# A change to a kernel

A Trainium2 kernel in Tile. Each change is traced through the code before it is run; then its result is given, and at the end why.

## The inputs

From the reference program:

~~~python
kernel_name = 'mk_adj_preln_d2_adj_512_d5d6c1'
def setup_inputs(seed: int = 0):
    np.random.seed(seed)
    _w = jnp.asarray
    def _rec_inputs():
        import jax
        import jax.numpy as jnp
        _gk = jax.random.key(seed)
        x = -0.0002928 + 1 * jax.random.normal(jax.random.fold_in(_gk, 1), (64, 256, 512), jnp.float32)
        _w = (1.0 + jnp.arange(256, dtype=jnp.float32)) ** -0.5
        _w = _w / _w.mean()
        _pij = jnp.clip(0.0625 * _w[:, None] * _w[None, :], 0.0, 1.0)
        _a = jax.random.uniform(jax.random.fold_in(_gk, 2), (256, 256)) < _pij
        _af = _a.astype(jnp.float32)
        adj = _af
        return x, adj
    x, adj = _rec_inputs()
    def _L0_gnn_setup():
        import jax, jax.numpy as jnp
        import numpy as np
        B, N, D, H = (4, 2048, 512, 8)
        HD = D // H
        key = jax.random.key(seed)
        ks = jax.random.split(key, 10)
        x = jax.random.normal(ks[0], (B, N, D), dtype=jnp.float32)
        adj = (jax.random.uniform(ks[1], (N, N)) < 0.1).astype(jnp.float32)
        s = 1.0 / np.sqrt(D)
        Wq = jax.random.normal(ks[2], (D, D), dtype=jnp.float32) * s
        Wk = jax.random.normal(ks[3], (D, D), dtype=jnp.float32) * s
        Wv = jax.random.normal(ks[4], (D, D), dtype=jnp.float32) * s
        Wo = jax.random.normal(ks[5], (D, D), dtype=jnp.float32) * s
        bq = jnp.zeros((D,), jnp.float32)
        bk = jnp.zeros((D,), jnp.float32)
        bv = jnp.zeros((D,), jnp.float32)
        bo = jnp.zeros((D,), jnp.float32)
        return {'x': x, 'adj': adj, 'Wq': Wq, 'bq': bq, 'Wk': Wk, 'bk': bk, 'Wv': Wv, 'bv': bv, 'Wo': Wo, 'bo': bo}
    _L0_gnn_all = _L0_gnn_setup()
    _L0_gnn_in = {k: v for k, v in _L0_gnn_all.items() if k in ('Wq', 'bq', 'Wk', 'bk', 'Wv', 'bv', 'Wo', 'bo', )}
    del _L0_gnn_all
    def _L1_gnn_setup():
        import jax, jax.numpy as jnp
        import numpy as np
        ALPHA = 0.2
        key = jax.random.key(seed)
        k0, k1, k2, k3 = jax.random.split(key, 4)
        B, N, C, F = (64, 1024, 512, 512)
        x = jax.random.normal(k0, (B, N, C), dtype=jnp.float32)
        W = jax.random.normal(k1, (C, F), dtype=jnp.float32) * (1.414 / np.sqrt(C + F))
        a = jax.random.normal(k2, (2 * F, 1), dtype=jnp.float32) * (1.414 / np.sqrt(2 * F + 1))
        beta = jnp.ones((1,), dtype=jnp.float32)
        mask = (jax.random.uniform(k3, (N, N)) < 0.3).astype(jnp.float32)
        return {'x': x, 'W': W, 'a': a, 'beta': beta, 'mask': mask}
    _L1_gnn_all = _L1_gnn_setup()
    _L1_gnn_in = {k: v for k, v in _L1_gnn_all.items() if k in ('W', 'a', 'beta', )}
    del _L1_gnn_all
    return {
        "x": x,
        "adj": adj,
        "L0_gnn_Wq": _L0_gnn_in["Wq"],
        "L0_gnn_bq": _L0_gnn_in["bq"],
        "L0_gnn_Wk": _L0_gnn_in["Wk"],
        "L0_gnn_bk": _L0_gnn_in["bk"],
        "L0_gnn_Wv": _L0_gnn_in["Wv"],
        "L0_gnn_bv": _L0_gnn_in["bv"],
        "L0_gnn_Wo": _L0_gnn_in["Wo"],
        "L0_gnn_bo": _L0_gnn_in["bo"],
        "L1_gnn_W": _L1_gnn_in["W"],
        "L1_gnn_a": _L1_gnn_in["a"],
        "L1_gnn_beta": _L1_gnn_in["beta"],
    }
~~~

## The kernel

This version passes the check below. Lines that stand in the diff are not repeated here, as marked.

~~~python
from contextlib import ExitStack
import concourse.bass as bass
import concourse.tile as tile
from concourse import mybir
from concourse.masks import make_identity
from concourse._compat import with_exitstack
F32 = mybir.dt.float32
I32 = mybir.dt.int32
AF = mybir.ActivationFunctionType
ALU = mybir.AluOpType
AX = mybir.AxisListType
ENG = mybir.EngineType
PSUM = bass.MemoryType.PSUM
P = 128
EPS = 1e-5
ALPHA = 0.2
SAFE = 1.0e30
@with_exitstack
def kernel_body(ctx: ExitStack, tc: tile.TileContext, x, adj, wq, bq, wk, bk, wv, bv, wo, bo, w, a, beta, out):
    nc = tc.nc
    B, N, D = x.shape
    H = 8
    HD = D // H
    HH = HD // 2
# ... lines 25 to 47 stand in the diff
    nc.gpsimd.memset(ones, 1.0)
    mhalf = const.tile([P, NT], F32, name="mhalf")
# ... lines 50 to 91 stand in the diff
        for k in range(NT):
# ... lines 93 to 334 stand in the diff
        nc.vector.tensor_scalar(ok, acc[:, j, :], SAFE, None, ALU.is_le)
        nc.vector.tensor_reduce(bad[:, j:j + 1], ok, AX.X, ALU.min)
    nc.vector.tensor_scalar(bad, bad, -1.0, 1.0, ALU.mult, ALU.add)
    ps = bank("count")
    nc.tensor.matmul(ps[:1, :2], ones[:, :1], bad, start=True, stop=True)
    count = const.tile([1, 1], F32, name="count_f")
    nc.vector.tensor_reduce(count, ps[:1, :2], AX.X, ALU.add)
# ... lines 342 to 370 stand in the diff
                for t in range(NT):
                    nc.scalar.activation(s[:, t, :], s[:, t, :], AF.Exp, bias=nmax[:, t:t + 1],
# ... lines 373 to 396 stand in the diff
def kernel(**inputs):
    import numpy as _np
    import concourse.bacc as _bacc
    import concourse.tile as _tile
    from concourse import mybir as _mybir
    from concourse.bass_utils import run_bass_kernel_spmd as _run
    nc = _bacc.Bacc("TRN2", target_bir_lowering=False, num_devices=1)
    arrays, args = {}, []
    for name in _INS:
        a = _np.ascontiguousarray(inputs[name])
        arrays[f"in_{name}_dram"] = a
        args.append(nc.dram_tensor(f"in_{name}_dram", a.shape, _mybir.dt.from_np(a.dtype), kind="ExternalInput").ap())
    for i, (shape, dtype) in enumerate(_OUTS):
        dt = _mybir.dt.from_np(_np.dtype(dtype))
        args.append(nc.dram_tensor(f"out_{i}_dram", shape, dt, kind="ExternalOutput").ap())
    with _tile.TileContext(nc) as tc:
        kernel_body(tc, *args)
    r = _run(nc, [arrays], core_ids=[0])
    got = tuple(r.results[0][f"out_{i}_dram"] for i in range(len(_OUTS)))
    return got[0]
~~~

## The check

Each version is built for the chip and then run in the instruction-level simulator with its race detector on. The run must end, and the outputs must be finite and agree with the reference within bounds. A version can fail by a data race, a semaphore race, a deadlock, NaN or inf, wrong values, a read of memory that it has not written, or a refusal by the build. The simulator fills memory that was never written with NaN and refuses most reads of bytes that still belong to an earlier tile. Tile gives a tile its slot at its first write; tiles of one tag take their slots in the order in which the code first writes them, while other ready work may be reordered; a deadlock over slots is found when the kernel is built. The race detector takes semaphore waits and drains, with what follows from them, as order. Queue order serves between TensorE's matmuls and transposes, except in the row-tile case below; on another engine it does not order a compute instruction's write after an earlier compute instruction's read, whatever the distance. It also counts as data races, when nothing orders them, two engines on one PSUM bank and 32-partition quadrant, reads included; two matmuls from different row tiles of one tiling mode into one bank and quadrant; and two Pool instructions in which different Q7 cores both read or both write the same 16 partitions, the cores being counted from each operand's start partition. A wait on an engine's compute instruction covers its earlier compute instructions. Most reads of SBUF or PSUM bytes last written under another tensor's name are refused, padding included.

## Change 1, to the kernel above

~~~diff
--- before.py
+++ after.py
@@ -25,23 +25,29 @@
     NT = N // P
     DC = D // P
     QSCALE = 1.0 / 8.0
-    assert HD == 64 and N == 256 and D == 512
+    NP = B // 2
+    assert HD == 64 and N == 256 and D == 512 and B % 2 == 0
     const = ctx.enter_context(tc.tile_pool(name="const", bufs=1))
-    X, XN, HT, QT, KT, V, PT, PP, OT, Y, H2, SC, ATT, ET, ZT, RS = ({} for _ in range(16))
     pools = {}
     def sb(shape, tag, name, bufs=2):
         return pools["sb"].tile(shape, F32, tag=tag, name=name, bufs=bufs)
+    BUFS = {"set": 13, "qk": 9, "v": 4, "pt": 4, "y": 4, "xr": 3, "e": 2, "eT": 2, "m": 2, "c": 2, "u": 4}
+    def blk(tag, name):
+        return sb([P, 2, N], tag, name, BUFS[tag])
     def bank(name):
         return pools["ps"].tile([P, 512], F32, tag="ps", name=name, bufs=8)
-    def load(b, src):
-        X[b] = sb([P, NT, D], "x", f"x_{b}", 4)
-        nc.sync.dma_start(X[b], src)
-    def graph(t, b):
-        return t[b].rearrange("(t p) c -> p t c", p=P)
+    def two(ps):
+        return ps.rearrange("p (j n) -> p j n", j=2)
     main = ExitStack()
     pools["sb"] = main.enter_context(tc.tile_pool(name="sb", bufs=1))
     pools["ps"] = main.enter_context(tc.tile_pool(name="ps", bufs=1, space=PSUM))
-    load(0, graph(x, 0))
+    XT, A, QK, V, PT, PP, OT, XR, Y, H2, SC, ATT, ET = ({} for _ in range(13))
+    def load(p):
+        for g in (2 * p, 2 * p + 1):
+            for t in range(NT):
+                XT[g, t] = sb([P, D], "xt", f"x_{g}_{t}", 4)
+                nc.sync.dma_start(XT[g, t], x[g, t * P:(t + 1) * P, :])
+    load(0)
     ident = const.tile([P, P], F32, name="ident")
     make_identity(nc, ident)
     ones = const.tile([P, P], F32, name="ones")
@@ -50,42 +56,45 @@
     nc.gpsimd.memset(mhalf, -0.5)
     acc = const.tile([P, 2, N], F32, name="acc")
     nc.gpsimd.memset(acc, 0.0)
-    def weight(name, src):
-        t = const.tile([P, DC, D], F32, name=name)
-        nc.sync.dma_start(t, src.rearrange("(c p) f -> p c f", p=P))
-        return t
+    def rows_in_order(src):
+        return src.rearrange("(r c p) f -> r p c f", r=2, c=2)
+    def wo_rows(src):
+        return src.rearrange("(q i s d) f -> q i d s f", q=2, i=4, s=2, d=HH)
+    def weight(name, src, permuted=False):
+        raw = const.tile([P, 3, 2, N], F32, name=f"{name}_b")
+        b12 = blk("set", f"{name}_b12")
+        tt = const.tile([P, 4, 2, N], F32, name=f"{name}_t")
+        for dst, r, f in ((raw[:, 0], 0, 0), (raw[:, 1], 1, 0), (b12, 0, 1), (raw[:, 2], 1, 1)):
+            if permuted:
+                for i in range(4):
+                    nc.sync.dma_start(dst[i * HH:(i + 1) * HH], wo_rows(src)[r, i, :, :, f * N:(f + 1) * N])
+            else:
+                nc.sync.dma_start(dst, rows_in_order(src)[r, :, :, f * N:(f + 1) * N])
+        b11, b21, b22 = (raw[:, i] for i in range(3))
+        t1, t2, t3, t4 = (tt[:, i] for i in range(4))
+        nc.vector.tensor_tensor(t1, b12, b11, ALU.subtract)
+        nc.vector.tensor_tensor(t2, b22, t1, ALU.subtract)
+        nc.vector.tensor_tensor(t3, b12, b22, ALU.subtract)
+        nc.vector.tensor_tensor(t4, b21, t2, ALU.subtract)
+        return {1: b11, 2: b21, 3: b22, 4: t4, 5: t1, 6: t2, 7: t3}, b12
     def column(name, src):
         t = const.tile([P, DC], F32, name=name)
         with nc.allow_non_contiguous_dma(reason="a bias, once"):
             nc.sync.dma_start(t, src.rearrange("(c p) -> p c", p=P))
         return t
-    def row(name, src):
-        t = const.tile([P, src.shape[0]], F32, name=name)
-        nc.sync.dma_start(t, src.partition_broadcast(P))
-        return t
-    wq_sb = weight("wq", wq)
-    wk_sb = weight("wk", wk)
+    WQ, _ = weight("wq", wq)
+    WK, _ = weight("wk", wk)
     bq_sb = column("bq", bq)
     bk_sb = column("bk", bk)
     adj_sb = const.tile([P, NT, N], F32, name="adj_sb")
     nc.sync.dma_start(adj_sb, adj.rearrange("(t p) k -> p t k", p=P))
-    wv_sb = weight("wv", wv)
-    bv_sb = row("bv", bv)
-    bo_sb = row("bo", bo)
-    if B > 1:
-        load(1, graph(x, 1))
-    wo_sb = const.tile([P, DC, D], F32, name="wo")
-    wo_v = wo.rearrange("(q i s d) f -> i d q s f", q=2, i=4, s=2, d=HH)
-    for i in range(4):
-        for q in range(2):
-            nc.sync.dma_start(wo_sb[i * HH:(i + 1) * HH, 2 * q:2 * q + 2, :], wo_v[i, :, q])
-    w_sb = weight("w", w)
-    beta_sb = row("beta", beta)
-    betai = const.tile([P, P], F32, name="betai")
+    WV, _ = weight("wv", wv)
+    betai = const.tile([P, 3 * P], F32, name="betai")
     war = const.tile([P, 2, D], F32, name="war")
     maskT = const.tile([P, NT, N], F32, name="maskT")
+    bo2 = const.tile([P, D], F32, name="bo2")
     def masks():
-        m = sb([P, NT, N], "e", "mask")
+        m = blk("e", "mask")
         nc.vector.tensor_scalar(m, adj_sb, -1.0, 1.0, ALU.mult, ALU.add)
         nc.scalar.activation(m, m, AF.Exp, scale=-1.0e9)
         ps = bank("maskt")
@@ -93,242 +102,398 @@
             for t in range(NT):
                 nc.tensor.transpose(ps[:, k * N + t * P:k * N + (t + 1) * P], m[:, t, k * P:(k + 1) * P], ident)
         nc.vector.tensor_copy(maskT, ps)
+    def along(ps, cols):
+        for c, col in enumerate(cols):
+            dg = sb([P, P], "dg", "dg")
+            nc.gpsimd.tensor_scalar(dg, ident, col, 1.0, ALU.mult, ALU.mult)
+            nc.tensor.matmul(ps[:, c * P:(c + 1) * P], ones, dg, start=True, stop=True)
+    def project_b():
+        WO, b12 = weight("wo", wo, True)
+        nc.sync.dma_start(bo2, bo.partition_broadcast(P))
+        bvc = sb([P, DC], "bvc", "bvc", 1)
+        with nc.allow_non_contiguous_dma(reason="a bias, once"):
+            bv_v = bv.rearrange("(q i s d) -> i d q s", q=2, i=4, s=2, d=HH)
+            for i in range(4):
+                for q in range(2):
+                    nc.sync.dma_start(bvc[i * HH:(i + 1) * HH, 2 * q:2 * q + 2], bv_v[i, :, q, :])
+        ps = bank("pbo")
+        for c in range(DC):
+            cb = sb([P, P], "dg", f"bvb_{c}")
+            nc.vector.tensor_scalar(cb, ones, bvc[:, c:c + 1], None, ALU.mult)
+            for f in range(2):
+                b = ((WO[1], b12), (WO[2], WO[3]))[c // 2][f]
+                nc.tensor.matmul(ps[:, f * N:(f + 1) * N], cb, b[:, c % 2, :], start=(c == 0 and f == 0),
+                                 stop=(c == DC - 1), skip_group_check=True)
+        nc.vector.tensor_tensor(bo2, bo2, ps, ALU.add)
+        return WO
     def project_a():
-        nc.vector.tensor_scalar(betai, ident, beta_sb, None, ALU.mult)
-        wa = sb([P, DC, 2], "wa", "wa", 1)
+        WW, b12 = weight("w", w)
+        bt = sb([P, 1], "bt", "beta", 1)
+        nc.sync.dma_start(bt, beta.partition_broadcast(P))
+        nc.gpsimd.memset(betai, 0.0)
+        nc.vector.tensor_scalar(betai[:, P:2 * P], ident, bt, None, ALU.mult)
+        wa = sb([P, 2, DC, 2], "wa", "wa", 1)
         for j in range(2):
-            aj = sb([P, D], "o", f"a_{j}")
+            aj = sb([P, D], "xr", f"a_{j}", BUFS["xr"])
             nc.sync.dma_start(aj, a[j * D:(j + 1) * D, 0].partition_broadcast(P))
             for c in range(DC):
-                prod = sb([P, D], "t", f"prod_{j}_{c}")
-                nc.vector.tensor_tensor(prod, w_sb[:, c, :], aj, ALU.mult)
-                nc.vector.tensor_reduce(wa[:, c, j:j + 1], prod, AX.X, ALU.add)
+                for f in range(2):
+                    b = ((WW[1], b12), (WW[2], WW[3]))[c // 2][f]
+                    prod = sb([P, N], "rec", f"prod_{j}_{c}_{f}")
+                    nc.vector.scalar_tensor_tensor(prod, b[:, c % 2, :], 1.0, aj[:, f * N:(f + 1) * N], op0=ALU.mult,
+                                                   op1=ALU.mult, accum_out=wa[:, j, c, f:f + 1])
+        nc.vector.tensor_tensor(wa[:, :, :, 0], wa[:, :, :, 0], wa[:, :, :, 1], ALU.add)
         for j in range(2):
             ps = bank(f"pwa_{j}")
-            for c in range(DC):
-                dg = sb([P, P], "dg", f"dga_{j}_{c}")
-                nc.vector.tensor_scalar(dg, ident, wa[:, c, j:j + 1], None, ALU.mult)
-                nc.tensor.matmul(ps[:, c * P:(c + 1) * P], ones, dg, start=True, stop=True)
+            along(ps, [wa[:, j, c, 0:1] for c in range(DC)])
             nc.vector.tensor_copy(war[:, j, :], ps)
-    def moments(src, name):
+        return WW
+    def moments(tiles, name):
         st = sb([P, NT, 6], "st", f"st_{name}", 3)
         mv = sb([P, NT, 2], "mv", f"mv_{name}", 3)
         rstd = sb([P, NT], "rstd", f"rstd_{name}", 3)
-        for t in range(NT):
-            nc.vector.bn_stats(st[:, t, :], src[:, t, :])
-            nc.vector.bn_aggr(mv[:, t, :], st[:, t, :])
+        nmr = sb([P, NT], "nmr", f"nmr_{name}", 3)
+        for t in range(NT):
+            if isinstance(tiles[t], tuple):
+                st2 = sb([P, 2, 6], "st2", f"st2_{name}_{t}", 4)
+                for f in range(2):
+                    nc.vector.bn_stats(st2[:, f, :], tiles[t][f])
+                nc.vector.bn_aggr(mv[:, t, :], st2)
+            else:
+                nc.vector.bn_stats(st[:, t, :], tiles[t])
+                nc.vector.bn_aggr(mv[:, t, :], st[:, t, :])
         nc.vector.tensor_scalar(rstd, mv[:, :, 1], EPS, None, ALU.add)
         nc.gpsimd.tensor_tensor(rstd, rstd, mhalf, ALU.pow)
-        return mv, rstd
-    def norm(b):
-        mv, rstd = moments(X[b], f"x{b}")
-        XN[b] = sb([P, NT, D], "ln", f"ln_{b}")
-        for t in range(NT):
-            nc.vector.tensor_scalar(XN[b][:, t, :], X[b][:, t, :], mv[:, t, 0:1], rstd[:, t:t + 1],
-                                    ALU.subtract, ALU.mult)
-        nc.gpsimd.tensor_tensor(X[b], X[b], bo_sb.unsqueeze(1).to_broadcast([P, NT, D]), ALU.add)
-    def norm_t(b):
-        xn = XN.pop(b)
-        HT[b] = sb([P, DC, N], "hT", f"hT_{b}")
-        for t in range(NT):
-            ps = bank(f"tr_h_{b}_{t}")
-            for c in range(DC):
-                nc.tensor.transpose(ps[:, c * P:(c + 1) * P], xn[:, t, c * P:(c + 1) * P], ident)
-            dst, src = HT[b][:, :, t * P:(t + 1) * P], ps.rearrange("p (c q) -> p c q", c=DC)
-            if t % 2:
-                nc.scalar.activation(dst, src, AF.Relu)
-            else:
-                nc.vector.tensor_scalar(dst, src, 0.0, None, ALU.max)
-        QT[b] = sb([P, DC, N], "qT", f"qT_{b}")
-        KT[b] = sb([P, DC, N], "kT", f"kT_{b}")
-    def project_qk(b, d):
-        ps = bank(f"qk_{b}_{d}")
-        for j, wj in enumerate((wq_sb, wk_sb)):
-            for c in range(DC):
-                nc.tensor.matmul(ps[:, j * N:(j + 1) * N], wj[:, c, d * P:(d + 1) * P], HT[b][:, c, :],
-                                 start=(c == 0), stop=(c == DC - 1))
-        nc.vector.tensor_scalar(QT[b][:, d, :], ps[:, :N], bq_sb[:, d:d + 1], None, ALU.add)
-        nc.scalar.activation(KT[b][:, d, :], ps[:, N:], AF.Identity, bias=bk_sb[:, d:d + 1])
-    def project_v(b):
-        V[b] = sb([P, NT, D], "v", f"v_{b}")
-        for t in range(NT):
-            ps = bank(f"pv_{b}_{t}")
-            for c in range(DC):
-                nc.tensor.matmul(ps, HT[b][:, c, t * P:(t + 1) * P], wv_sb[:, c, :],
-                                 start=(c == 0), stop=(c == DC - 1))
-            nc.vector.tensor_tensor(V[b][:, t, :], ps, bv_sb, ALU.add)
-        HT.pop(b)
+        nc.vector.scalar_tensor_tensor(nmr, mv[:, :, 0], -1.0, rstd, op0=ALU.mult, op1=ALU.mult)
+        return rstd, nmr
+    def unit(name, mm, put11, put12, put21, put22):
+        st = {}
+        def first():
+            st["a"] = bank(f"{name}_p1")
+            mm(1, st["a"], True)
+            st["u2"] = blk("u", f"{name}_u2")
+            nc.scalar.copy(st["u2"], two(st["a"]))
+        def fourth():
+            st["d"] = bank(f"{name}_p4")
+            mm(4, st["d"], True)
+        def second():
+            mm(2, st["a"], False)
+            put11(st["a"])
+        def sixth():
+            c = bank(f"{name}_p6")
+            mm(6, c, True)
+            nc.vector.tensor_tensor(st["u2"], two(c), st["u2"], ALU.add)
+        def seventh():
+            c = bank(f"{name}_p7")
+            mm(7, c, True)
+            st["u3"] = blk("u", f"{name}_u3")
+            nc.vector.tensor_tensor(st["u3"], two(c), st["u2"], ALU.add)
+        def fifth():
+            st["b"] = bank(f"{name}_p5")
+            mm(5, st["b"], True)
+            put22(st["b"], st["u3"])
+            put21(st["d"], st["u3"])
+        def third():
+            mm(3, st["b"], False)
+            put12(st["b"], st["u2"])
+        return [first, fourth, second, sixth, seventh, fifth, third]
+    def combine(s, a21=None, a22=None):
+        v, sub, add = nc.vector, ALU.subtract, ALU.add
+        for i, kind in ((7, "s3"), (5, "s1"), (6, "s2"), (3, "s4")):
+            s[i] = blk("set", f"{kind}_{s['name']}")
+        a21(s[7], sub, s[1])
+        a22(s[5], add, s["a21"])
+        v.tensor_tensor(s[6], s[5], s[1], sub)
+        v.tensor_tensor(s[3], s[2], s[6], sub)
+    def norm(p):
+        for g in (2 * p, 2 * p + 1):
+            rstd, nmr = moments([XT[g, t] for t in range(NT)], f"x{g}")
+            for t in range(NT):
+                nc.scalar.activation(XT[g, t], XT[g, t], AF.Identity, bias=nmr[:, t:t + 1], scale=rstd[:, t:t + 1])
+    def norm_t(p):
+        s = A["h", p] = {"name": f"h{p}"}
+        pss = {}
+        for gi in range(2):
+            g = 2 * p + gi
+            for half in range(2):
+                ps = pss[gi, half] = bank(f"tr_{g}_{half}")
+                for c in range(2):
+                    for t in range(NT):
+                        f0 = (2 * half + c) * P
+                        nc.tensor.transpose(ps[:, c * N + t * P:c * N + (t + 1) * P], XT[g, t][:, f0:f0 + P], ident)
+                dst = blk("set", f"h_{g}_{half}")
+                nc.scalar.activation(dst, two(ps), AF.Relu)
+                s[(1, 2, "a21", 4)[2 * gi + half]] = dst
+        def relu_of(ps):
+            return lambda dst, op, other: nc.vector.scalar_tensor_tensor(dst, two(ps), 0.0, other, op0=ALU.max, op1=op)
+        combine(s, relu_of(pss[1, 0]), relu_of(pss[1, 1]))
+        for g in (2 * p, 2 * p + 1):
+            for t in range(NT):
+                XT.pop((g, t))
+    def unit_qk(p, ft):
+        s = A["h", p]
+        def mm(i, ps, start):
+            for j, wj in enumerate((WQ, WK)):
+                for c in range(2):
+                    nc.tensor.matmul(ps[:, j * N:(j + 1) * N], wj[i][:, c, ft * P:(ft + 1) * P], s[i][:, c, :],
+                                     start=(start and j == 0 and c == 0), stop=(c == 1), skip_group_check=True)
+        def new(gi, fh):
+            d = 2 * fh + ft
+            QK[2 * p + gi, d] = blk("qk", f"qk_{2 * p + gi}_{d}")
+            return QK[2 * p + gi, d], (bq_sb[:, d:d + 1], bk_sb[:, d:d + 1])
+        def put11(ps):
+            dst, bias = new(0, 0)
+            for j in range(2):
+                nc.scalar.activation(dst[:, j, :], ps[:, j * N:(j + 1) * N], AF.Identity, bias=bias[j])
+        def put(gi, fh):
+            def do(ps, u):
+                dst, bias = new(gi, fh)
+                for j in range(2):
+                    nc.vector.scalar_tensor_tensor(dst[:, j, :], ps[:, j * N:(j + 1) * N], bias[j], u[:, j, :],
+                                                   op0=ALU.add, op1=ALU.add)
+            return do
+        return unit(f"qk_{p}_{ft}", mm, put11, put(0, 1), put(1, 0), put(1, 1))
+    def nodes_mm(s, wj):
+        def mm(i, ps, start):
+            for t in range(NT):
+                for c in range(2):
+                    nc.tensor.matmul(ps[:, t * N:(t + 1) * N], s[i][:, c, t * P:(t + 1) * P], wj[i][:, c, :],
+                                     start=(start and t == 0 and c == 0), stop=(c == 1), skip_group_check=True)
+        return mm
+    def unit_v(p):
+        def new(gi, fh):
+            V[2 * p + gi, fh] = blk("v", f"v_{2 * p + gi}_{fh}")
+            return V[2 * p + gi, fh]
+        def put(gi, fh):
+            return lambda ps, u: nc.vector.tensor_tensor(new(gi, fh), two(ps), u, ALU.add)
+        return unit(f"v_{p}", nodes_mm(A["h", p], WV), lambda ps: nc.scalar.copy(new(0, 0), two(ps)),
+                    put(0, 1), put(1, 0), put(1, 1))
     def scores(b, q):
         pss = [bank(f"sc_{b}_{q}_{i}") for i in range(4)]
         for pair in range(2):
+            qk = QK[b, 2 * q + pair]
             for k in range(NT):
                 for h in range(2):
                     hs = slice(h * HD, (h + 1) * HD)
-                    nc.tensor.matmul(pss[2 * pair + h][:, k * N:(k + 1) * N],
-                                     KT[b][hs, 2 * q + pair, k * P:(k + 1) * P], QT[b][hs, 2 * q + pair, :],
-                                     start=True, stop=True)
+                    nc.tensor.matmul(pss[2 * pair + h][:, k * N:(k + 1) * N], qk[hs, 1, k * P:(k + 1) * P],
+                                     qk[hs, 0, :], start=True, stop=True)
         for i in range(4):
-            pt = PT[b, q, i] = sb([P, NT, N], "pt", f"pt_{b}_{q}_{i}", 8)
-            nc.scalar.activation(pt, pss[i], AF.Exp, scale=QSCALE)
+            pt = PT[b, q, i] = blk("pt", f"pt_{b}_{q}_{i}")
+            nc.scalar.activation(pt, two(pss[i]), AF.Exp, scale=QSCALE)
             nc.gpsimd.tensor_tensor(pt, pt, maskT, ALU.mult)
-            pp = PP[b, q, i] = sb([P, N], "pp", f"pp_{b}_{q}_{i}", 8)
+            pp = PP[b, q, i] = sb([P, N], "pp", f"pp_{b}_{q}_{i}", 4)
             nc.gpsimd.tensor_tensor(pp, pt[:, 0, :], pt[:, 1, :], ALU.add)
-    def weigh(b, q, pts, name):
+        for pair in range(2):
+            QK.pop((b, 2 * q + pair))
+    def weigh(v, pts, name):
         ps = bank(f"av_{name}")
         for s in range(2):
             for k in range(NT):
                 for i in range(4):
-                    c0 = (4 * q + i) * HD + s * HH
-                    nc.tensor.matmul(ps[i * HH:(i + 1) * HH, s * N:(s + 1) * N], V[b][:, k, c0:c0 + HH],
+                    c0 = i * HD + s * HH
+                    nc.tensor.matmul(ps[i * HH:(i + 1) * HH, s * N:(s + 1) * N], v[:, k, c0:c0 + HH],
                                      pts[i][:, k, :], start=(k == 0), stop=(k == NT - 1))
         return ps
     def values(b, q):
-        if q == 0:
-            OT[b] = sb([P, DC, N], "oT", f"oT_{b}", 3)
-        ps = weigh(b, q, [PT.pop((b, q, i)) for i in range(4)], f"{b}_{q}")
+        ps = weigh(V.pop((b, q)), [PT.pop((b, q, i)) for i in range(4)], f"{b}_{q}")
         sums = bank(f"sm_{b}_{q}")
         for i in range(4):
             nc.tensor.matmul(sums[i * HH:(i + 1) * HH, :N], ones[:, :HH], PP.pop((b, q, i)), start=True, stop=True)
         rec = sb([P, N], "rec", f"rec_{b}_{q}")
         nc.vector.reciprocal(rec, sums[:, :N])
-        nc.vector.tensor_tensor(acc[:, 0, :], acc[:, 0, :], sums[:, :N], ALU.add)
+        nc.vector.tensor_tensor(acc[:, 0, :], sums[:, :N], acc[:, 0, :], ALU.add)
         nc.gpsimd.tensor_tensor(acc[:, 1, :], acc[:, 1, :], rec, ALU.add)
-        nc.vector.tensor_tensor(OT[b][:, 2 * q:2 * q + 2, :], ps.rearrange("p (s n) -> p s n", s=2),
-                                rec.unsqueeze(1).to_broadcast([P, 2, N]), ALU.mult)
-    def project_o(b):
-        Y[b] = sb([P, NT, D], "y", f"y_{b}", 3)
-        for t in range(NT):
-            ps = bank(f"po_{b}_{t}")
-            for c in range(DC):
-                nc.tensor.matmul(ps, OT[b][:, c, t * P:(t + 1) * P], wo_sb[:, c, :],
-                                 start=(c == 0), stop=(c == DC - 1))
-            nc.vector.tensor_tensor(Y[b][:, t, :], ps, X[b][:, t, :], ALU.add)
-        for d in (OT, X, QT, KT, V):
-            d.pop(b)
-    def gat_nodes(b):
-        mv, rstd = moments(Y[b], f"y{b}")
-        nmr = sb([P, NT], "nmr", f"nmr_{b}", 3)
-        nc.vector.scalar_tensor_tensor(nmr, mv[:, :, 0], -1.0, rstd, op0=ALU.mult, op1=ALU.mult)
-        h2 = H2[b] = sb([P, NT, D], "h2", f"h2_{b}", 3)
-        sc = SC[b] = sb([P, NT, 2], "s12", f"s12_{b}", 3)
-        for t in range(NT):
-            nc.scalar.activation(h2[:, t, :], Y[b][:, t, :], AF.Relu, bias=nmr[:, t:t + 1], scale=rstd[:, t:t + 1])
+        OT[b, q] = blk("set", f"oT_{b}_{q}")
+        nc.vector.tensor_tensor(OT[b, q], two(ps), rec.unsqueeze(1).to_broadcast([P, 2, N]), ALU.mult)
+    def combine_o(p):
+        s = A["o", p] = {"name": f"o{p}"}
+        for i, key in ((1, (0, 0)), (2, (0, 1)), ("a21", (1, 0)), (4, (1, 1))):
+            s[i] = OT.pop((2 * p + key[0], key[1]))
+        def of(src):
+            return lambda dst, op, other: nc.gpsimd.tensor_tensor(dst, src, other, op)
+        combine(s, of(s["a21"]), of(s[4]))
+    def residual(p, gi, fh):
+        g = 2 * p + gi
+        r = XR[g, fh] = blk("xr", f"xr_{g}_{fh}")
+        nc.sync.dma_start(r, x[g].rearrange("(t p) c -> p t c", p=P)[:, :, fh * N:(fh + 1) * N])
+        nc.gpsimd.tensor_tensor(r, r, bo2[:, fh * N:(fh + 1) * N].unsqueeze(1).to_broadcast([P, 2, N]), ALU.add)
+    def unit_o(p):
+        def new(gi, fh):
+            g = 2 * p + gi
+            Y[g, fh] = blk("y", f"y_{g}_{fh}")
+            return Y[g, fh], XR.pop((g, fh))
+        def put11(ps):
+            y, r = new(0, 0)
+            nc.vector.tensor_tensor(y, two(ps), r, ALU.add)
+        def put22(ps, u):
+            y, r = new(1, 1)
+            nc.vector.tensor_tensor(y, two(ps), u, ALU.add)
+            nc.vector.tensor_tensor(y, y, r, ALU.add)
+        def put(gi, fh):
+            def do(ps, u):
+                y, r = new(gi, fh)
+                nc.vector.tensor_tensor(two(ps), two(ps), u, ALU.add)
+                nc.vector.tensor_tensor(y, two(ps), r, ALU.add)
+            return do
+        return unit(f"o_{p}", nodes_mm(A.pop(("o", p)), WO), put11, put(0, 1), put(1, 0), put22)
+    def gat_nodes(g):
+        rstd, nmr = moments([(Y[g, 0][:, t, :], Y[g, 1][:, t, :]) for t in range(NT)], f"y{g}")
+        h2 = H2[g] = sb([P, NT, D], "h2", f"h2_{g}")
+        sc = SC[g] = sb([P, NT, 2], "s12", f"s12_{g}", 3)
+        for t in range(NT):
+            for f in range(2):
+                nc.scalar.activation(h2[:, t, f * N:(f + 1) * N], Y[g, f][:, t, :], AF.Relu, bias=nmr[:, t:t + 1],
+                                     scale=rstd[:, t:t + 1])
             for j in range(2):
-                pr = sb([P, D], "t", f"pr_{b}_{t}_{j}")
+                pr = sb([P, D], "m", f"pr_{g}_{t}_{j}", BUFS["m"])
                 nc.vector.scalar_tensor_tensor(pr, h2[:, t, :], 1.0, war[:, j, :], op0=ALU.mult, op1=ALU.mult,
                                                accum_out=sc[:, t, j:j + 1])
-    def gat_scores(b):
-        sc = SC.pop(b)
-        ps = bank(f"pe_{b}")
-        for t in range(NT):
-            dg = sb([P, P], "dg", f"dg_{b}_{t}")
-            nc.gpsimd.tensor_scalar(dg, ident, sc[:, t, 1:2], 1.0, ALU.mult, ALU.mult)
-            nc.tensor.matmul(ps[:, t * P:(t + 1) * P], ones, dg, start=True, stop=True)
-        raw = sb([P, NT, N], "raw", f"raw_{b}")
-        for t in range(NT):
-            nc.scalar.activation(raw[:, t, :], ps[:, :N], AF.Identity, bias=sc[:, t, 0:1])
-        e = ATT[b] = sb([P, NT, N], "e", f"e_{b}")
-        nc.vector.scalar_tensor_tensor(e, raw, ALPHA, raw, op0=ALU.mult, op1=ALU.max)
+    def gat_scores(g):
+        sc = SC.pop(g)
+        ps = bank(f"pe_{g}")
+        along(ps, [sc[:, t, 1:2] for t in range(NT)])
+        e = ATT[g] = blk("e", f"e_{g}")
+        for t in range(NT):
+            nc.scalar.activation(e[:, t, :], ps[:, :N], AF.Identity, bias=sc[:, t, 0:1])
+        nc.vector.scalar_tensor_tensor(e, e, ALPHA, e, op0=ALU.mult, op1=ALU.max)
         nc.vector.tensor_tensor(e, e, adj_sb, ALU.mult)
-        nmax = sb([P, NT], "gmax", f"gmax_{b}", 3)
-        ssum = sb([P, NT], "gsum", f"gsum_{b}", 3)
+        nmax = sb([P, NT], "gmax", f"gmax_{g}", 3)
+        ssum = sb([P, NT], "gsum", f"gsum_{g}", 3)
         nc.vector.tensor_reduce(nmax, e, AX.X, ALU.max, negate=True)
         for t in range(NT):
             nc.scalar.activation(e[:, t, :], e[:, t, :], AF.Exp, bias=nmax[:, t:t + 1],
                                  accum_out=ssum[:, t:t + 1])
-        for t in range(NT):
-            blk = e[:, t, t * P:(t + 1) * P]
-            nc.vector.scalar_tensor_tensor(blk, betai, ssum[:, t:t + 1], blk, op0=ALU.mult, op1=ALU.add)
-        RS[b] = sb([P, 2, NT], "rs", f"rs_{b}", 3)
-        nc.vector.reciprocal(RS[b][:, 0, :], ssum)
-        nc.vector.tensor_scalar(RS[b][:, 1, :], RS[b][:, 0, :], -1.0, None, ALU.mult)
-    def transposed(e, dst, name):
-        ps = bank(f"at_{name}")
+        nc.vector.reciprocal(ssum, ssum)
+        for t in range(NT):
+            nc.vector.scalar_tensor_tensor(e[:, t, :], e[:, t, :], ssum[:, t:t + 1],
+                                           betai[:, (1 - t) * P:(3 - t) * P], op0=ALU.mult, op1=ALU.add)
+    def gat_t(g):
+        e = ATT.pop(g)
+        ET[g] = blk("eT", f"eT_{g}")
+        ps = bank(f"at_{g}")
         for k in range(NT):
             for t in range(NT):
-                nc.tensor.transpose(ps[:, k * N + t * P:k * N + (t + 1) * P], e(t)[:, k * P:(k + 1) * P], ident)
-        nc.vector.tensor_copy(dst, ps)
-    def gat_t(b):
-        e = ATT.pop(b)
-        ET[b] = sb([P, NT, N], "eT", f"eT_{b}")
-        transposed(lambda t: e[:, t, :], ET[b], f"g{b}")
-    def gat_z(b):
-        h2, eT = H2.pop(b), ET.pop(b)
-        ZT[b] = sb([P, DC, N], "zT", f"zT_{b}")
-        for f2 in range(DC // 2):
-            ps = bank(f"pz_{b}_{f2}")
-            for f in range(2):
-                fs = slice((2 * f2 + f) * P, (2 * f2 + f + 1) * P)
-                for k in range(NT):
-                    nc.tensor.matmul(ps[:, f * N:(f + 1) * N], h2[:, k, fs], eT[:, k, :],
-                                     start=(k == 0), stop=(k == NT - 1))
-            dst = ZT[b][:, 2 * f2:2 * f2 + 2, :]
-            if f2 % 2:
-                nc.vector.tensor_copy(dst, ps)
-            else:
-                nc.scalar.copy(dst, ps)
-    def gat_out(b, dst):
-        zT, y, rs = ZT.pop(b), Y.pop(b), RS.pop(b)
-        for t in range(NT):
-            ps = bank(f"pg_{b}_{t}")
-            for c in range(DC):
-                nc.tensor.matmul(ps, zT[:, c, t * P:(t + 1) * P], w_sb[:, c, :],
-                                 start=(c == 0), stop=(c == DC - 1))
-            m = sb([P, D], "t", f"m_{b}_{t}")
-            nc.scalar.activation(m, ps, AF.Relu, scale=rs[:, 1, t:t + 1])
-            g = sb([P, D], "g", f"g_{b}_{t}")
-            nc.scalar.activation(g, ps, AF.Relu, scale=rs[:, 0, t:t + 1])
+                nc.tensor.transpose(ps[:, k * N + t * P:k * N + (t + 1) * P], e[:, t, k * P:(k + 1) * P], ident)
+        nc.vector.tensor_copy(ET[g], two(ps))
+    def gat_z(p):
+        s = A["z", p] = {"name": f"z{p}"}
+        pss = {}
+        for gi in range(2):
+            g = 2 * p + gi
+            h2, eT = H2.pop(g), ET.pop(g)
+            for half in range(2):
+                ps = pss[gi, half] = bank(f"pz_{g}_{half}")
+                for f in range(2):
+                    fs = slice((2 * half + f) * P, (2 * half + f + 1) * P)
+                    for k in range(NT):
+                        nc.tensor.matmul(ps[:, f * N:(f + 1) * N], h2[:, k, fs], eT[:, k, :],
+                                         start=(k == 0), stop=(k == NT - 1))
+                dst = blk("set", f"z_{g}_{half}")
+                nc.scalar.copy(dst, two(ps))
+                s[(1, 2, "a21", 4)[2 * gi + half]] = dst
+        def of(ps):
+            return lambda dst, op, other: nc.vector.tensor_tensor(dst, two(ps), other, op)
+        combine(s, of(pss[1, 0]), of(pss[1, 1]))
+    def unit_w(p):
+        def elu(src, gi, fh):
+            g = 2 * p + gi
+            m = blk("m", f"m_{g}_{fh}")
+            nc.scalar.activation(m, src, AF.Relu, scale=-1.0)
             nc.scalar.activation(m, m, AF.Exp, scale=-1.0)
-            o = sb([P, D], "o", f"o_{b}_{t}")
-            nc.vector.scalar_tensor_tensor(o, m, -1.0, y[:, t, :], op0=ALU.add, op1=ALU.add)
-            nc.vector.tensor_tensor(o, o, g, ALU.add)
-            nc.sync.dma_start(dst[:, t, :], o)
+            nc.vector.scalar_tensor_tensor(m, m, -1.0, Y.pop((g, fh)), op0=ALU.add, op1=ALU.add)
+            o = blk("c", f"o_{g}_{fh}")
+            nc.vector.scalar_tensor_tensor(o, src, 0.0, m, op0=ALU.max, op1=ALU.add)
+            nc.sync.dma_start(out[g].rearrange("(t p) c -> p t c", p=P)[:, :, fh * N:(fh + 1) * N], o)
+        def put22(ps, u):
+            c = blk("c", f"c22_{p}")
+            nc.vector.tensor_tensor(c, two(ps), u, ALU.add)
+            elu(c, 1, 1)
+        def put(gi, fh):
+            def do(ps, u):
+                nc.vector.tensor_tensor(two(ps), two(ps), u, ALU.add)
+                elu(two(ps), gi, fh)
+            return do
+        return unit(f"w_{p}", nodes_mm(A.pop(("z", p)), WW), lambda ps: elu(two(ps), 0, 0), put(0, 1), put(1, 0),
+                    put22)
+    def run(steps):
+        for step in steps:
+            step()
     with tc.manual_schedule(engines={ENG.PE}):
         norm(0)
         norm_t(0)
-        for d in range(DC):
-            project_qk(0, d)
+        ua, ub = unit_qk(0, 0), unit_qk(0, 1)
+        run(ua[:6])
+        run(ub[:1])
+        run(ua[6:])
+        run(ub[1:6])
         masks()
-        project_v(0)
-        if B > 1:
+        uv = unit_v(0)
+        run(uv[:1])
+        run(ub[6:])
+        run(uv[1:6])
+        WO = project_b()
+        run(uv[6:])
+        A.pop(("h", 0))
+        if NP > 1:
+            load(1)
             norm(1)
-        for b in range(B + 2):
-            now, nxt, prev, last = b < B, b + 1 < B, 0 <= b - 1 < B, 0 <= b - 2 < B
+        WW = None
+        for p in range(NP + 2):
+            now, nxt, prev, last = p < NP, p + 1 < NP, 0 <= p - 1 < NP, 0 <= p - 2 < NP
+            g0, g1 = 2 * p, 2 * p + 1
             if now:
-                scores(b, 0)
-            if last:
-                gat_t(b - 2)
+                scores(g0, 0)
+            if prev:
+                combine_o(p - 1)
+                residual(p - 1, 0, 0)
+                residual(p - 1, 1, 1)
+                residual(p - 1, 1, 0)
+            uw = unit_w(p - 2) if last else []
+            run(uw[:6])
+            if now:
+                values(g0, 0)
+                scores(g0, 1)
+            run(uw[6:])
+            uo = unit_o(p - 1) if prev else []
+            run(uo[:6])
+            if prev:
+                residual(p - 1, 0, 1)
             if nxt:
-                if b + 2 < B:
-                    load(b + 2, graph(x, b + 2))
-                norm_t(b + 1)
-            if last:
-                gat_z(b - 2)
-            if nxt:
-                project_qk(b + 1, 0)
+                norm_t(p + 1)
             if now:
-                values(b, 0)
-                scores(b, 1)
-            if last:
-                gat_out(b - 2, graph(out, b - 2))
+                values(g0, 1)
+                scores(g1, 0)
+            run(uo[6:])
             if prev:
-                project_o(b - 1)
-                gat_nodes(b - 1)
-            if nxt:
-                project_qk(b + 1, 1)
+                gat_nodes(g0 - 2)
+                gat_nodes(g1 - 2)
+            ua, ub, uv = (unit_qk(p + 1, 0), unit_qk(p + 1, 1), unit_v(p + 1)) if nxt else ([], [], [])
+            run(ua[:6])
             if now:
-                values(b, 1)
-            if nxt:
-                project_qk(b + 1, 2)
-                project_qk(b + 1, 3)
-            if b == 0:
-                project_a()
+                values(g1, 0)
+                scores(g1, 1)
+            if p == 0:
+                WW = project_a()
+            run(ua[6:])
             if prev:
-                gat_scores(b - 1)
-            if nxt:
-                project_v(b + 1)
-                if b + 2 < B:
-                    norm(b + 2)
+                gat_scores(g0 - 2)
+                gat_scores(g1 - 2)
+            if p + 2 < NP:
+                load(p + 2)
+            run(ub[:6])
+            if prev:
+                gat_t(g0 - 2)
+                gat_t(g1 - 2)
+            if now:
+                values(g1, 1)
+            run(ub[6:])
+            run(uv[:6])
+            if p + 2 < NP:
+                norm(p + 2)
+            if prev:
+                gat_z(p - 1)
+            run(uv[6:])
+            A.pop(("h", p + 1), None)
     bad = sb([P, 2], "bad", "bad", 1)
     for j in range(2):
         ok = sb([P, N], "rec", f"ok_{j}")
@@ -342,29 +507,45 @@
     flag = const.tile([1, 1], I32, name="flag")
     nc.vector.tensor_copy(flag, count)
     main.close()
-    def general(src, dst):
-        b = "f"
-        load(b, src)
-        norm(b)
-        norm_t(b)
-        for d in range(DC):
-            project_qk(b, d)
-        project_v(b)
-        mask = sb([P, NT, N], "mask", "fmask", 1)
-        nc.vector.tensor_scalar(mask, adj_sb, -1.0, 1.0, ALU.mult, ALU.add)
-        nc.vector.tensor_scalar(mask, mask, -1.0e9, None, ALU.mult)
-        OT[b] = sb([P, DC, N], "oT", f"oT_{b}", 1)
+    def general(src, dst, W, mask):
+        xt = sb([P, NT, D], "x", "fx", 1)
+        nc.sync.dma_start(xt, src)
+        xn = sb([P, NT, D], "xn", "fxn", 1)
+        rstd, nmr = moments([xt[:, t, :] for t in range(NT)], "fx")
+        for t in range(NT):
+            nc.scalar.activation(xn[:, t, :], xt[:, t, :], AF.Identity, bias=nmr[:, t:t + 1], scale=rstd[:, t:t + 1])
+        hT = sb([P, DC, N], "hT", "fhT", 1)
+        for t in range(NT):
+            ps = bank(f"ftr_{t}")
+            for c in range(DC):
+                nc.tensor.transpose(ps[:, c * P:(c + 1) * P], xn[:, t, c * P:(c + 1) * P], ident)
+            nc.scalar.activation(hT[:, :, t * P:(t + 1) * P], ps.rearrange("p (c q) -> p c q", c=DC), AF.Relu)
+        qk = []
+        for j, bias in enumerate((bq_sb, bk_sb)):
+            qk.append(sb([P, DC, N], f"qk{j}", f"fqk{j}", 1))
+            for d in range(DC):
+                ps = bank(f"fqk_{j}_{d}")
+                for c in range(DC):
+                    nc.tensor.matmul(ps[:, :N], W[j][:, c, d * P:(d + 1) * P], hT[:, c, :], start=(c == 0),
+                                     stop=(c == DC - 1))
+                nc.scalar.activation(qk[j][:, d, :], ps[:, :N], AF.Identity, bias=bias[:, d:d + 1])
+        v = sb([P, NT, D], "v", "fv", 1)
+        for t in range(NT):
+            ps = bank(f"fv_{t}")
+            for c in range(DC):
+                nc.tensor.matmul(ps, hT[:, c, t * P:(t + 1) * P], W[2][:, c, :], start=(c == 0), stop=(c == DC - 1))
+            nc.scalar.copy(v[:, t, :], ps)
+        oT = sb([P, DC, N], "oT", "foT", 1)
         for q in range(2):
             pts = []
             for i in range(4):
                 hs = slice((i % 2) * HD, (i % 2 + 1) * HD)
                 ps = bank(f"fsc_{q}_{i}")
                 for t in range(NT):
-                    nc.tensor.matmul(ps[:, t * N:(t + 1) * N], QT[b][hs, 2 * q + i // 2, t * P:(t + 1) * P],
-                                     KT[b][hs, 2 * q + i // 2, :], start=True, stop=True)
+                    nc.tensor.matmul(ps[:, t * N:(t + 1) * N], qk[0][hs, 2 * q + i // 2, t * P:(t + 1) * P],
+                                     qk[1][hs, 2 * q + i // 2, :], start=True, stop=True)
                 s = sb([P, NT, N], "s", f"fs_{q}_{i}", 2)
-                nc.vector.scalar_tensor_tensor(s.rearrange("p t k -> p (t k)"), ps, QSCALE,
-                                               mask.rearrange("p t k -> p (t k)"), op0=ALU.mult, op1=ALU.add)
+                nc.vector.scalar_tensor_tensor(s, two(ps), QSCALE, mask, op0=ALU.mult, op1=ALU.add)
                 nmax = sb([P, NT], "nmax", f"fnmax_{q}_{i}", 2)
                 ssum = sb([P, NT], "ssum", f"fssum_{q}_{i}", 2)
                 nc.vector.tensor_reduce(nmax, s, AX.X, ALU.max, negate=True)
@@ -373,24 +554,69 @@
                                          accum_out=ssum[:, t:t + 1])
                 nc.vector.reciprocal(ssum, ssum)
                 nc.vector.tensor_tensor(s, s, ssum.unsqueeze(2).to_broadcast([P, NT, N]), ALU.mult)
-                pts.append(sb([P, NT, N], "pt", f"fpt_{q}_{i}", 8))
-                transposed(lambda t: s[:, t, :], pts[i], f"f{q}_{i}")
-            ps = weigh(b, q, pts, f"f{q}")
-            nc.vector.tensor_copy(OT[b][:, 2 * q:2 * q + 2, :], ps.rearrange("p (s n) -> p s n", s=2))
-        project_o(b)
-        gat_nodes(b)
-        gat_scores(b)
-        gat_t(b)
-        gat_z(b)
-        gat_out(b, dst)
+                pts.append(sb([P, NT, N], "pt", f"fpt_{q}_{i}", 4))
+                ps = bank(f"fat_{q}_{i}")
+                for k in range(NT):
+                    for t in range(NT):
+                        nc.tensor.transpose(ps[:, k * N + t * P:k * N + (t + 1) * P], s[:, t, k * P:(k + 1) * P],
+                                            ident)
+                nc.vector.tensor_copy(pts[i], two(ps))
+            ps = weigh(v[:, :, q * N:(q + 1) * N], pts, f"f{q}")
+            nc.vector.tensor_copy(oT[:, 2 * q:2 * q + 2, :], two(ps))
+        nc.gpsimd.tensor_tensor(xt, xt, bo2.unsqueeze(1).to_broadcast([P, NT, D]), ALU.add)
+        for f in range(2):
+            Y["f", f] = sb([P, NT, N], f"y{f}", f"fy{f}", 1)
+            for t in range(NT):
+                ps = bank(f"fo_{t}_{f}")
+                for c in range(DC):
+                    nc.tensor.matmul(ps[:, :N], oT[:, c, t * P:(t + 1) * P], W[3][:, c, f * N:(f + 1) * N],
+                                     start=(c == 0), stop=(c == DC - 1))
+                nc.vector.tensor_tensor(Y["f", f][:, t, :], ps[:, :N], xt[:, t, f * N:(f + 1) * N], ALU.add)
+        gat_nodes("f")
+        gat_scores("f")
+        gat_t("f")
+        h2, eT = H2.pop("f"), ET.pop("f")
+        zT = sb([P, DC, N], "zT", "fzT", 1)
+        for f in range(DC):
+            ps = bank(f"fz_{f}")
+            for k in range(NT):
+                nc.tensor.matmul(ps[:, :N], h2[:, k, f * P:(f + 1) * P], eT[:, k, :], start=(k == 0),
+                                 stop=(k == NT - 1))
+            nc.scalar.copy(zT[:, f, :], ps[:, :N])
+        for t in range(NT):
+            ps = bank(f"fg_{t}")
+            for c in range(DC):
+                nc.tensor.matmul(ps, zT[:, c, t * P:(t + 1) * P], W[4][:, c, :], start=(c == 0), stop=(c == DC - 1))
+            m = sb([P, D], "m", f"fm_{t}", 2)
+            nc.scalar.activation(m, ps, AF.Relu, scale=-1.0)
+            nc.scalar.activation(m, m, AF.Exp, scale=-1.0)
+            o = sb([P, D], "o", f"fo_{t}", 2)
+            nc.vector.tensor_scalar(o, ps, 0.0, -1.0, ALU.max, ALU.add)
+            nc.vector.tensor_tensor(o, o, m, ALU.add)
+            for f in range(2):
+                nc.vector.tensor_tensor(o[:, f * N:(f + 1) * N], o[:, f * N:(f + 1) * N], Y["f", f][:, t, :], ALU.add)
+            nc.sync.dma_start(dst[:, t, :], o)
     again = nc.values_load(flag, min_val=0, max_val=2 * P)
     with tc.If(again > 0):
         with ExitStack() as st:
             pools["sb"] = st.enter_context(tc.tile_pool(name="fsb", bufs=1))
             pools["ps"] = st.enter_context(tc.tile_pool(name="fps", bufs=1, space=PSUM))
+            W = []
+            for j, src in enumerate((wq, wk, wv, wo, w)):
+                t = sb([P, DC, D], f"w{j}", f"fw{j}", 1)
+                if j == 3:
+                    for i in range(4):
+                        for q in range(2):
+                            nc.sync.dma_start(t[i * HH:(i + 1) * HH, 2 * q:2 * q + 2, :], wo_rows(src)[q, i])
+                else:
+                    nc.sync.dma_start(t, src.rearrange("(c p) f -> p c f", p=P))
+                W.append(t)
+            mask = sb([P, NT, N], "mask", "fmask", 1)
+            nc.vector.tensor_scalar(mask, adj_sb, -1.0, 1.0, ALU.mult, ALU.add)
+            nc.vector.tensor_scalar(mask, mask, -1.0e9, None, ALU.mult)
             with tc.For_i(0, B, 1) as i:
                 general(x[bass.ds(i, 1)].rearrange("o (t p) c -> p (o t) c", p=P),
-                        out[bass.ds(i, 1)].rearrange("o (t p) c -> p (o t) c", p=P))
+                        out[bass.ds(i, 1)].rearrange("o (t p) c -> p (o t) c", p=P), W, mask)
 _INS = ['x', 'adj', 'L0_gnn_Wq', 'L0_gnn_bq', 'L0_gnn_Wk', 'L0_gnn_bk', 'L0_gnn_Wv', 'L0_gnn_bv',
         'L0_gnn_Wo', 'L0_gnn_bo', 'L1_gnn_W', 'L1_gnn_a', 'L1_gnn_beta']
 _OUTS = [((64, 256, 512), 'float32')]
~~~

### Trace

1. Hunks in order.
   - Setup: pairs `NP = B // 2`, `BUFS`, `blk` (2048 B), `two`; `load` into tag "xt".
   - `weight`: quadrants b11, b21, b22 and t1..t4 in const, b12 in "set"; `wo` permuted.
   - `project_b` folds bv into `bo2`; `project_a` builds `betai`, `war`.
   - `moments` also returns `nmr`, with split rows through "st2"; `unit`/`combine` form a seven-product scheme with tags "u" and "set" and "ps" banks.
   - Projections, scores, values, residual and GAT on pairs; a new step order; a rewritten fallback `general`.

2. Does the SBUF fit? Const bytes per partition: raw 5×6144=30720, tt 5×8192=40960, ident+ones 1024, acc 2048, adj 2048, betai 1536, war 4096, maskT 2048, bo2 2048, five small tiles padded to 32 B, 160: 86688. Main: set 26624, qk 18432, v, pt, y and u 8192 each, xr 6144, e, eT, m and c 4096 each: 100352. Then xt 8192, pp 4096, rec 2048, dg 1024, h2 8192: 123904. Small tags (st, mv, rstd, nmr, st2, s12, gmax, gsum, bvc, bt, wa, bad) about 1184: 125088. The sum is 211776 against 224−16, about 208 KiB, the usable figure the Trainium skill gives on its SBUF page. It fits by about 1 KB.

3. Fallback, after `main.close()`: W 40960, h2, pt and the qk pair 8192 each, ten 4 KiB groups (x, xn, hT, v, oT, s, e, eT, zT, y0+y1), m and o 8192, mask 2048, dg 1024: about 118 KB, under the about 126 KB left.

4. Is the algebra right? `combine`: s7=A21−A11, s5=A21+A22, s6=s5−A11, s3=A12−s6. `weight`: t1=b12−b11, t2=b22−t1, t3=b12−b22, t4=b21−t2. In s7·t3 both signs flip, so the product stands; A22·t4 is the negated usual term, and `put21` adds it. U2=P1+P6, U3=U2+P7. Outputs: C11=P1+P2, C22=U3+P5, C21=U3+P4, C12=P5+P3+U2. These match Winograd's form. `s[(1, 2, "a21", 4)[2 * gi + half]]` puts graphs on rows and feature halves on columns, agreeing with `rows_in_order`.

5. Do PSUM accumulations survive? In `first`, only j=0,c=0 (or t=0,c=0) has start; the other column half finds cleared bits and overwrites, then adds at c=1. `second` uses start=False throughout, so P2 adds onto P1 in both halves. The PSUM page says `first_mm` clears the whole bank over the written quadrants and a flagless matmul adds where the bit is set. All outputs span 128 partitions, and ScalarE's intervening read changes no bit. `fifth` then `third` in bank b is identical; `put22` only reads b. The in-place VectorE adds happen after the last matmul of their bank. `project_b` starts only at c=0,f=0, by the same reasoning.

6. Are `wo` and bv consistent with OT? OT partition is i·32+d, middle index s, block q. `wo_rows(src)[r, i]` gives [d, s, f] for destination partitions i·32; `bvc` uses the same order. Attention rows sum to one after `rec`, so bv@Wo may move into `bo2`. V's half fh is the head group q, with `c0 = i * HD + s * HH`. Consistent.

7. GAT: e·(1/ssum)+betai slice. t=0 takes columns 128..383, [βI,0]; t=1 takes 0..255, [0,βI]. The old scaling by RS disappears consistently. ELU: exp(−relu(−x))−1+max(x,0)+y. Correct.

8. Can "set" (13) lock? Before the loop: 3 weight b12s, 8 for h0, wo's b12: 12. Pair 0: h1 keeps 7 after a21, OT 4, w's b12: 12. Middle trip at `gat_z`: uv[:6] has consumed all of h except s3 (1), OT 4, z 8: exactly 13. uv[6:] then frees h.

9. Next trip, `combine_o`: z 7 + OT 4 = 11, s7 and s5 make 13, a21 frees one for s6, and s3 must wait. Does its release depend on it? TensorE runs scores(g0,0), then uw's `mm(1)`, which reads z[1], already written, and needs no o tile. z[1] is then released, so s3 proceeds. OT[g0,0] follows after uw[:6] has freed six z tiles. No cycle.

10. Other tags. "qk": 8 per pair; at ua[:6] two old plus three new. "pt"/"pp": four each, every `scores` follows the prior `values` on TensorE. "v": allocated after values(g1,1). "y": uw[:6] and uw[6:] consume the old four before uo. "xr": the fourth residual comes after `put11` popped one. "xt": load(p+2) follows norm_t(p+1). "u": at most two u2 plus a u3. "c": c22 and o_11 occupy two, with o_00 leaving by DMA. "e", "eT", "h2": two per pair, consumed the same trip.

11. Banks: eight. Between [:6] and [6:] only b stays open; scores adds four, pz four. Their releases need only slots freed by earlier TensorE work.

12. Unwritten reads or races? In `moments` the tuple path leaves `st` unwritten and also unread; `st2` halves are both written before `bn_aggr`. `wa` is filled by eight accumulations per j before the add. `betai` is memset whole before its middle is replaced. GpSimd operands are all SBUF starting at partition 0. In scores the two row tiles h still go to separate banks. Cross-engine sharing of `pss` in `norm_t` (ScalarE, then VectorE) is within one tile, which Tile serializes.

13. Last trips: p=NP has prev and last, p=NP+1 only last; `unit_w` pops z and Y made one trip earlier. No key is missing.

14. Nothing found fails. The tightest places are the about 1 KB of SBUF margin and the 13 "set" slots at `gat_z`; the riskiest new access is `combine_o`'s s3, closed by `run(uw[:6])`, whose first matmul releases z[1]. The forecast is a pass, with residual doubt on allocator overhead.

Verdict before the run: it passes the check (chance of passing: 82 in 100).

### Result

The version passed the check. It also gave the right result on a Trainium2 chip.

## Why change 1 passed

A near version deadlocked:

~~~text
DeadlockException: Deadlock detected!
Tile xr_1_1_1006 (needed by I-1007, InstDMACopy from kernel.py::317) is waiting for a slot of tag 'xr' of pool 'sb' (bufs=3); all of that tag's slots are held by a_0_733, a_1_751, xr_0_0_1003.
Tile x_6_0_1428 (needed by I-1429, InstDMACopy from kernel.py::49) is waiting for a slot of tag 'xt' of pool 'sb' (bufs=4); all of that tag's slots are held by x_4_0_805, x_4_1_807, x_5_0_809, x_5_1_811.
Tile prod_0_0_0_735 (needed by I-736, InstTensorScalarPtr from kernel.py::142) is waiting for a slot of tag 'pp' of pool 'sb' (bufs=4); all of that tag's slots are held by pp_1_1_0_700, pp_1_1_1_705, pp_1_1_2_710, pp_1_1_3_715.
[cut]
~~~

From that version to this one:

~~~diff
--- before.py
+++ after.py
@@ -115,5 +115,6 @@
             bv_v = bv.rearrange("(q i s d) -> i d q s", q=2, i=4, s=2, d=HH)
             for i in range(4):
-                nc.sync.dma_start(bvc[i * HH:(i + 1) * HH].rearrange("p (q s) -> p q s", q=2), bv_v[i])
+                for q in range(2):
+                    nc.sync.dma_start(bvc[i * HH:(i + 1) * HH, 2 * q:2 * q + 2], bv_v[i, :, q, :])
         ps = bank("pbo")
         for c in range(DC):
@@ -139,5 +140,5 @@
                 for f in range(2):
                     b = ((WW[1], b12), (WW[2], WW[3]))[c // 2][f]
-                    prod = sb([P, N], "pp", f"prod_{j}_{c}_{f}", 4)
+                    prod = sb([P, N], "rec", f"prod_{j}_{c}_{f}")
                     nc.vector.scalar_tensor_tensor(prod, b[:, c % 2, :], 1.0, aj[:, f * N:(f + 1) * N], op0=ALU.mult,
                                                    op1=ALU.mult, accum_out=wa[:, j, c, f:f + 1])
~~~

The most breakable place is `project_a`, which sits in TensorE's fixed order between `scores(g1, 1)` and `values(g1, 1)`. Its scratch tile now takes tag "rec": `prod = sb([P, N], "rec", f"prod_{j}_{c}_{f}")`. The previous "rec" tile there, `rec_1_0`, comes from `values(g1, 0)`, whose matmuls precede `project_a`. Its readers are the `acc` add and the `OT` multiply, so nothing later on TensorE is needed to free a slot. `rec_1_1` is first written after all sixteen `prod` tiles.

The near version put `prod` in "pp" (4 slots). The message says `prod_0_0_0_735` waits while `pp_1_1_0_700` to `pp_1_1_3_715` hold all four. They are released only by the `sums` matmuls in `values(g1, 1)`. On TensorE those stand behind the `along` matmuls of `project_a`, which need `wa`, which needs every `prod`. That is the cycle. The "xr" wait names `a_0` and `a_1`, both read by the `prod` instructions, so it follows from the cycle; the "xt" wait is likely downstream too.

The deciding rule, from the code and the message: a tile of a tag must not wait for a slot whose release stands later on TensorE than the work depending on that tile. The near version deadlocked in the build, so it gave no program for a chip; this version also ran correctly on one.

The trace in hindsight. The forecast was right. Recounted: const 86688 B, main 125088 B, about 1 KB spare. One count is off, without effect on the verdict: step 8's "exactly 13" at `gat_z` counts all eight z tiles as live at once, but `a21` is last read when s5 is written, before s6 and s3. With that slot freed, as steps 8 and 9 do elsewhere, 12 are needed there. The count of 13 can be met at `combine_o` in step 9, with z 7, OT 4, s7 and s5.

Steps 8 to 10 decided it by following slot release against TensorE order. Step 10's "every `scores` follows the prior `values` on TensorE" is enough for "pp" only because `prod` is not in that tag. Yet step 10 never walks "rec", where `prod` shares two slots with `rec`, nor the position of `project_a` between `scores(g1, 1)` and `values(g1, 1)`. So the one place the near version broke was not examined. The pass settles the doubt in step 14 about allocator overhead. No run result is printed that exercises the fallback separately.

To carry over. When a one-time block with TensorE work is placed inside a fixed TensorE order, check each tag its scratch tiles borrow: where such a tile has to wait for a slot and TensorE work of the block depends on that tile, the holder it waits for must not be one whose release stands after that work on TensorE.
